# A change to a kernel

A Trainium2 kernel in raw Bass. Each change is traced through the code before it is run; then its result is given, and at the end why.

## The inputs

From the reference program:

~~~python
kernel_name = 'mk_dlrm_tower_d1_rec_r8_9862b5'
~~~

The reference program's inputs, by name, type and shape:

~~~text
dense_ctx: float32 [2048, 16]
ids: int32 [2048, 27]
tbl_0: float32 [125000, 128]
tbl_1: float32 [12500, 128]
tbl_2: float32 [12500, 128]
tbl_3: float32 [1250, 128]
tbl_4: float32 [1000, 128]
tbl_5: float32 [1000, 128]
tbl_6: float32 [12500, 128]
tbl_7: float32 [1000, 128]
tbl_8: float32 [12500, 128]
tbl_9: float32 [12500, 128]
tbl_10: float32 [1250, 128]
tbl_11: float32 [1000, 128]
tbl_12: float32 [1250, 128]
tbl_13: float32 [1000, 128]
tbl_14: float32 [1250, 128]
tbl_15: float32 [12500, 128]
tbl_16: float32 [1000, 128]
tbl_17: float32 [12500, 128]
tbl_18: float32 [1000, 128]
tbl_19: float32 [1250, 128]
tbl_20: float32 [1250, 128]
tbl_21: float32 [1000, 128]
tbl_22: float32 [1000, 128]
tbl_23: float32 [1000, 128]
tbl_24: float32 [1250, 128]
tbl_25: float32 [1000, 128]
tbl_26: float32 [1000, 128]
W_top1: float32 [367, 512]
b_top1: float32 [512]
W_top2: float32 [512, 256]
b_top2: float32 [256]
W_top3: float32 [256, 1]
~~~

## The kernel

This version passes the check below.

~~~python
import concourse.bass as bass
from concourse import mybir
from contextlib import ExitStack
BATCH = 2048
FEATURES = 27
TABLE_ROWS = [125000, 12500, 12500, 1250, 1000, 1000, 12500, 1000, 12500, 12500, 1250, 1000, 1250, 1000, 1250, 12500,
              1000, 12500, 1000, 1250, 1250, 1000, 1000, 1000, 1250, 1000, 1000]
DIM = 128
DENSE = 16
HIDDEN1 = 512
HIDDEN2 = 256
P = 128
N_LOOKUP = 8
LOOKUP_ROWS = min(TABLE_ROWS)
LOOKUP = [f for f in range(FEATURES) if TABLE_ROWS[f] == LOOKUP_ROWS][:N_LOOKUP]
GATHER = [f for f in range(FEATURES) if f not in LOOKUP]
PART_ROWS = 8
LOOKUP_PARTS = LOOKUP_ROWS // PART_ROWS
ORDER = GATHER + LOOKUP
CHUNK = 256
N_CHUNKS = BATCH // CHUNK
GROUP = 4
LANE = CHUNK // GROUP
HALVES = CHUNK // P
COLS = GROUP * FEATURES
PAIRS = 2
PAIR_USED = GROUP // PAIRS * FEATURES
PAIR_COLS = 64
USED_COLS = PAIR_COLS + PAIR_USED
DIST = (FEATURES - 1) // 2
N_TILE = FEATURES // 3
PAIR_ROWS = N_TILE * DIST
DENSE_ROWS = (P - PAIR_ROWS, DENSE - (P - PAIR_ROWS), 0)
K_ROWS = tuple(PAIR_ROWS + d for d in DENSE_ROWS)
F_PER_SLOT = 4
SLOTS = [list(range(f, min(f + F_PER_SLOT, len(GATHER)))) for f in range(0, len(GATHER), F_PER_SLOT)]
N_GATHERS = HALVES * len(SLOTS)
T_PER_BANK = 4
N_GRAMS = LANE // T_PER_BANK
X_ROWS = FEATURES + DIST
UNIT_ROWS = 4
UNITS_PER_TABLE = PART_ROWS // UNIT_ROWS
N_UNITS = N_LOOKUP * UNITS_PER_TABLE
UNIT_RING = 4
LOOKUP_BANKS = 2
GATHER_BANKS = 2
STAGES = 4
FIRST_RATIO = 1.4
TABLES_AHEAD = 2
def first_order():
    order, gathers = [], 0
    for k in range(2 * N_LOOKUP):
        order.append((("lookup0", "lookup1")[k // N_LOOKUP], k % N_LOOKUP))
        while gathers < N_GATHERS and (gathers + 2) * FIRST_RATIO <= k + 1:
            order.append(("gather", gathers))
            gathers += 1
    return order + [("gather", k) for k in range(gathers, N_GATHERS)]
def step_order(with_gather, with_lookup):
    order = []
    gathers = iter(range(N_GATHERS))
    def gather():
        k = next(gathers, None)
        if with_gather and k is not None:
            order.append(("gather", k))
    for b in range(N_GRAMS):
        order.append(("gram", b))
        if b % 5 == 4:
            gather()
    mlp = {N_LOOKUP - 3: "layer1", N_LOOKUP - 2: "layer2", N_LOOKUP - 1: "layer3"}
    for k in range(N_LOOKUP):
        if with_lookup:
            order.append(("lookup", k))
        if k in mlp:
            order.append((mlp[k], 0))
        gather()
    return order
def dlrm_tower(nc, dense_t, ids, lookup_ids, tables, w1, b1, w2, b2, w3, y_out):
    fp32, fp32r, i32 = mybir.dt.float32, mybir.dt.float32r, mybir.dt.int32
    ALU, ACT = mybir.AluOpType, mybir.ActivationFunctionType
    o1_tiles, o2_tiles = HIDDEN1 // P, HIDDEN2 // P
    with ExitStack() as ctx:
        def sbuf(name, shape, dt=fp32):
            return ctx.enter_context(nc.sbuf_tensor(name, shape, dt))
        def psum(name):
            return ctx.enter_context(nc.psum_tensor(name, [P, 512], fp32))
        def semaphore(name):
            return ctx.enter_context(nc.semaphore(name))
        x_dram = nc.dram_tensor("gram_dram", [X_ROWS, FEATURES, GROUP, LANE], fp32, kind="Internal").ap()
        identity = sbuf("identity", [P, P])
        index = [sbuf(f"index{p}", [P, HALVES, FEATURES], i32) for p in range(2)]
        rows = [sbuf(f"rows{g}", [P, len(SLOTS[g]) * DIM]) for g in range(len(SLOTS))]
        table_hi = sbuf("table_hi", [LOOKUP_PARTS, N_LOOKUP, PART_ROWS, DIM], fp32r)
        table_lo = sbuf("table_lo", [LOOKUP_PARTS, N_LOOKUP, PART_ROWS, DIM], fp32r)
        row_number_int = sbuf("row_number_int", [P, PART_ROWS], i32)
        row_number = sbuf("row_number", [P, PART_ROWS])
        ids_all = sbuf("ids_all", [P, N_LOOKUP, CHUNK], i32)
        one_hot = [sbuf(f"one_hot{i}", [LOOKUP_PARTS, UNIT_ROWS, CHUNK], fp32r) for i in range(UNIT_RING)]
        emb = [sbuf(f"emb{p}", [P, LANE, PAIRS, PAIR_COLS]) for p in range(2)]
        gram = sbuf("gram", [P, PAIR_USED, LANE])
        z = sbuf("z", [P, 3, CHUNK])
        w1_sb = sbuf("w1_sb", [P, 3, HIDDEN1])
        w2_sb = sbuf("w2_sb", [P, o1_tiles, HIDDEN2])
        w3_sb = sbuf("w3_sb", [P, o2_tiles])
        b1_sb = sbuf("b1_sb", [P, o1_tiles])
        b2_sb = sbuf("b2_sb", [P, o2_tiles])
        h1 = sbuf("h1", [P, o1_tiles, CHUNK])
        h2 = sbuf("h2", [P, o2_tiles, CHUNK])
        y_sb = sbuf("y_sb", [1, CHUNK])
        gather_ps = [psum(f"gather_ps{i}") for i in range(GATHER_BANKS)]
        lookup_ps = [psum(f"lookup_ps{i}")[:, 0:CHUNK] for i in range(LOOKUP_BANKS)]
        gram_ps = [psum(f"gram_ps{i}") for i in range(2)]
        h1_ps = [psum(f"h1_ps{i}") for i in range(2)]
        h2_ps = h1_ps[1]
        y_ps = h1_ps[0][0:1, 0:CHUNK]
        weights_in = semaphore("weights_in")
        ident_zero = semaphore("ident_zero")
        consts_ready = semaphore("consts_ready")
        row_number_ready = semaphore("row_number_ready")
        stage_in = [semaphore(f"stage_in{i}") for i in range(STAGES)]
        table_hi_ready = semaphore("table_hi_ready")
        table_lo_ready = semaphore("table_lo_ready")
        pad_ready = semaphore("pad_ready")
        index_ready = [semaphore(f"index_ready{p}") for p in range(2)]
        rows_in = [semaphore(f"rows_in{g}") for g in range(len(SLOTS))]
        transposed = semaphore("transposed")
        gather_out = semaphore("gather_out")
        ids_ready = semaphore("ids_ready")
        unit_ready = semaphore("unit_ready")
        unit_free = semaphore("unit_free")
        lookup_out = semaphore("lookup_out")
        gram_full = semaphore("gram_full")
        gram_out_act = semaphore("gram_out_act")
        gram_out_dve = semaphore("gram_out_dve")
        x_written = semaphore("x_written")
        z_ready = semaphore("z_ready")
        l1_full = semaphore("l1_full")
        h1_ready = semaphore("h1_ready")
        l2_full = semaphore("l2_full")
        h2_ready = semaphore("h2_ready")
        l3_full = semaphore("l3_full")
        y_ready = semaphore("y_ready")
        y_stored = semaphore("y_stored")
        sp_passed = semaphore("sp_passed")
        pool_passed = semaphore("pool_passed")
        ROWS_FREE = len(SLOTS)
        GATHER_FREE = GATHER_BANKS
        LOOKUP_FREE = LOOKUP_BANKS
        GRAM_FREE = 2
        DMA_FREE = 16
        N_WEIGHTS = 7
        X_WRITES = 16 * 2 * GROUP
        Z_READS = 16 * 5
        def settle(engine):
            engine.sem_inc(sp_passed if engine is nc.sync else pool_passed, 1)
        def gram_block(q, b):
            return gram[64 * q:64 * q + PAIR_USED, :, b * T_PER_BANK:(b + 1) * T_PER_BANK]
        def gram_block_ps(q, b):
            src = gram_ps[b % 2][64 * q:64 * q + PAIR_USED, 0:T_PER_BANK * COLS]
            return src.rearrange("m (t c) -> m c t", c=COLS)[:, q * PAIR_USED:(q + 1) * PAIR_USED, :]
        def stage(i):
            flat = emb[1][:, :, :, :].rearrange("p t q c -> p (t q c)")
            return flat[0:LOOKUP_PARTS, i * PART_ROWS * DIM:(i + 1) * PART_ROWS * DIM]
        block = ctx.enter_context(nc.Block())
        @block.sync
        def _(sp):
            sp.sem_inc(x_written, DMA_FREE)
            sp.sem_inc(z_ready, DMA_FREE)
            sp.sem_inc(y_stored, DMA_FREE)
            def load_index(c, p):
                src = ids[bass.ds(c * CHUNK, CHUNK), :].rearrange("(h p) f -> p h f", p=P)
                sp.dma_start(index[p][:, :, :], src).then_inc(index_ready[p], 16)
            def load_ids(c):
                src = lookup_ids[:, bass.ds(c * CHUNK, CHUNK)]
                sp.dma_start(ids_all[:, :, :], src.partition_broadcast(P)).then_inc(ids_ready, 16)
            def load_table(k):
                src = tables[LOOKUP[k]].rearrange("(p r) d -> p (r d)", r=PART_ROWS)
                sp.dma_start(stage(k % STAGES), src).then_inc(stage_in[k % STAGES], 16)
            load_index(0, 0)
            load_ids(0)
            for k in range(STAGES):
                load_table(k)
            load_index(1, 1)
            for k in range(STAGES, N_LOOKUP):
                sp.wait_ge(table_hi_ready, k - STAGES + 1)
                sp.wait_ge(table_lo_ready, k - STAGES + 1)
                load_table(k)
            k0 = 0
            for k in range(3):
                sp.dma_start(w1_sb[0:K_ROWS[k], k, :], w1[k0:k0 + K_ROWS[k], :]).then_inc(weights_in, 16)
                k0 += K_ROWS[k]
            sp.dma_start(w2_sb[:, :, :], w2.rearrange("(k p) o -> p k o", p=P)).then_inc(weights_in, 16)
            sp.dma_start(w3_sb[:, :], w3).then_inc(weights_in, 16)
            sp.dma_start(b1_sb[:, :], b1).then_inc(weights_in, 16)
            sp.dma_start(b2_sb[:, :], b2).then_inc(weights_in, 16)
            sp.wait_ge(unit_ready, N_UNITS)
            load_ids(1)
            def step(c, p, prefetch):
                if prefetch:
                    sp.wait_ge(unit_ready, (c + 2) * N_UNITS)
                    settle(sp)
                    load_ids(c + 2)
                    sp.wait_ge(transposed, (c + 1) * N_GATHERS + ROWS_FREE)
                    settle(sp)
                    load_index(c + 2, p)
                sp.wait_ge(gram_out_act, (c + 1) * N_GRAMS + GRAM_FREE)
                sp.wait_ge(gram_out_dve, (c + 1) * N_GRAMS + GRAM_FREE)
                settle(sp)
                sp.wait_ge(z_ready, c * Z_READS + DMA_FREE)
                settle(sp)
                for s in range(GROUP):
                    r = 64 * (s // 2) + FEATURES * (s % 2)
                    cols = slice(FEATURES * (s % 2), FEATURES * (s % 2 + 1))
                    sp.dma_start(x_dram[0:FEATURES, :, s, :], gram[r:r + FEATURES, cols, :]
                                 ).then_inc(x_written, 16)
                    sp.dma_start(x_dram[FEATURES:X_ROWS, :, s, :], gram[r:r + DIST, cols, :]
                                 ).then_inc(x_written, 16)
                sp.wait_ge(l1_full, c + 1)
                sp.wait_ge(x_written, (c + 1) * X_WRITES + DMA_FREE)
                settle(sp)
                row = FEATURES * CHUNK
                for k in range(3):
                    n0 = k * N_TILE
                    src = bass.AP(x_dram.tensor, (n0 + 1) * row + n0 * CHUNK,
                                  [[row + CHUNK, N_TILE], [row, DIST], [1, CHUNK]])
                    sp.dma_start(z[0:PAIR_ROWS, k, :], src).then_inc(z_ready, 16)
                sp.dma_start(z[PAIR_ROWS:K_ROWS[0], 0, :],
                             dense_t[0:DENSE_ROWS[0], bass.ds(c * CHUNK, CHUNK)]).then_inc(z_ready, 16)
                sp.dma_start(z[PAIR_ROWS:K_ROWS[1], 1, :],
                             dense_t[DENSE_ROWS[0]:DENSE, bass.ds(c * CHUNK, CHUNK)]).then_inc(z_ready, 16)
                sp.wait_ge(y_ready, c + 2)
                settle(sp)
                sp.dma_start(y_out[bass.ds(c * CHUNK, CHUNK), :].rearrange("b o -> o b"),
                             y_sb[:, :]).then_inc(y_stored, 16)
            with sp.Fori(0, N_CHUNKS // 2 - 1) as i:
                step(i * 2, 0, True)
                step(i * 2 + 1, 1, True)
            step(N_CHUNKS - 2, 0, False)
            step(N_CHUNKS - 1, 1, False)
            sp.wait_ge(y_stored, 16 * N_CHUNKS + DMA_FREE)
        @block.gpsimd
        def _(pool):
            def gathers(c, p, use):
                pool.wait_ge(index_ready[p], (use + 1) * 16)
                settle(pool)
                for k in range(N_GATHERS):
                    h, g = divmod(k, len(SLOTS))
                    pool.wait_ge(transposed, c * N_GATHERS + k + 1)
                    settle(pool)
                    for j, n in enumerate(SLOTS[g]):
                        f = ORDER[n]
                        pool.indirect_dma_start(
                            rows[g][:, j * DIM:(j + 1) * DIM], None, tables[f],
                            bass.IndirectOffsetOnAxis(index[p][:, h, f:f + 1], 0)).then_inc(rows_in[g], 16)
            nc.gpsimd.iota(row_number_int[:, :], [[1, PART_ROWS]], base=0, channel_multiplier=PART_ROWS
                           ).then_inc(consts_ready, 1)
            nc.gpsimd.memset(identity[:, :], 0.0).then_inc(ident_zero, 1)
            pool.wait_ge(ident_zero, 1)
            nc.gpsimd.affine_select(out=identity[:, :], in_=identity[:, :], compare_op=ALU.not_equal, fill=1.0,
                                    base=0, pattern=[[-1, P]], channel_multiplier=1).then_inc(consts_ready, 1)
            with pool.Fori(0, N_CHUNKS // 2) as i:
                gathers(i * 2, 0, i)
                gathers(i * 2 + 1, 1, i)
        @block.tensor
        def _(pe):
            pe.sem_inc(transposed, ROWS_FREE)
            pe.sem_inc(unit_free, UNIT_RING)
            pe.sem_inc(l1_full, 1)
            def gather(c, k):
                g = k % len(SLOTS)
                pe.wait_ge(rows_in[g], (c * HALVES + k // len(SLOTS) + 1) * 16 * len(SLOTS[g]))
                pe.wait_ge(gather_out, c * N_GATHERS + k + 1)
                for j in range(len(SLOTS[g])):
                    last = nc.tensor.transpose(gather_ps[k % GATHER_BANKS][:, j * P:(j + 1) * P],
                                               rows[g][:, j * DIM:(j + 1) * DIM], identity[:, :])
                last.then_inc(transposed, 1)
            def lookup(c, k):
                pe.wait_ge(lookup_out, c * N_LOOKUP + k + 1)
                for u in range(UNITS_PER_TABLE):
                    unit = k * UNITS_PER_TABLE + u
                    pe.wait_ge(unit_ready, c * N_UNITS + unit + 1)
                    for r in range(UNIT_ROWS):
                        row = u * UNIT_ROWS + r
                        for table in (table_hi, table_lo):
                            last = nc.tensor.matmul(lookup_ps[k % LOOKUP_BANKS], table[:, k, row, :],
                                                    one_hot[unit % UNIT_RING][:, r, :],
                                                    start=(row == 0 and table is table_hi),
                                                    stop=(row == PART_ROWS - 1 and table is table_lo))
                    last.then_inc(unit_free, 1)
            def gram_bank(c, p, b):
                pe.wait_ge(gram_out_act, c * N_GRAMS + b + 1)
                pe.wait_ge(gram_out_dve, c * N_GRAMS + b + 1)
                for t in range(T_PER_BANK):
                    group = emb[p][:, b * T_PER_BANK + t, :, :]
                    last = nc.tensor.matmul(gram_ps[b % 2][0:USED_COLS, t * COLS:(t + 1) * COLS],
                                            group.rearrange("d q c -> d (q c)")[:, 0:USED_COLS],
                                            group[:, :, 0:PAIR_USED],
                                            start=True, stop=True)
                last.then_inc(gram_full, 1)
            def layer1(c):
                pe.wait_ge(z_ready, (c + 1) * Z_READS + DMA_FREE)
                pe.wait_ge(y_ready, c + 1)
                for o in range(o1_tiles):
                    for k in range(3):
                        last = nc.tensor.matmul(h1_ps[o // 2][:, (o % 2) * CHUNK:(o % 2 + 1) * CHUNK],
                                                w1_sb[0:K_ROWS[k], k, o * P:(o + 1) * P], z[0:K_ROWS[k], k, :],
                                                start=(k == 0), stop=(k == 2))
                last.then_inc(l1_full, 1)
            def layer2(c):
                pe.wait_ge(h1_ready, c + 1)
                for o in range(o2_tiles):
                    for k in range(o1_tiles):
                        last = nc.tensor.matmul(h2_ps[:, o * CHUNK:(o + 1) * CHUNK],
                                                w2_sb[:, k, o * P:(o + 1) * P], h1[:, k, :],
                                                start=(k == 0), stop=(k == o1_tiles - 1))
                last.then_inc(l2_full, 1)
            def layer3(c):
                pe.wait_ge(h2_ready, c + 1)
                for k in range(o2_tiles):
                    last = nc.tensor.matmul(y_ps, w3_sb[:, k:k + 1], h2[:, k, :],
                                            start=(k == 0), stop=(k == o2_tiles - 1))
                last.then_inc(l3_full, 1)
            def step(c, p, with_gather, with_lookup):
                pe.wait_ge(gather_out, (c + 1) * N_GATHERS + GATHER_FREE)
                pe.wait_ge(lookup_out, (c + 1) * N_LOOKUP + LOOKUP_FREE)
                for what, k in step_order(with_gather, with_lookup):
                    if what == "gram":
                        gram_bank(c, p, k)
                    elif what == "gather":
                        gather(c + 1, k)
                    elif what == "lookup":
                        lookup(c + 2, k)
                    elif what == "layer1":
                        layer1(c)
                    elif what == "layer2":
                        layer2(c)
                    else:
                        layer3(c)
            pe.wait_ge(consts_ready, 2)
            for what, k in first_order():
                if what == "gather":
                    gather(0, k)
                elif what == "lookup0":
                    pe.wait_ge(table_hi_ready, k + 1)
                    pe.wait_ge(table_lo_ready, k + 1)
                    lookup(0, k)
                else:
                    lookup(1, k)
            pe.wait_ge(pad_ready, 2)
            pe.wait_ge(weights_in, 16 * N_WEIGHTS)
            with pe.Fori(0, N_CHUNKS // 2 - 1) as i:
                step(i * 2, 0, True, True)
                step(i * 2 + 1, 1, True, True)
            step(N_CHUNKS - 2, 0, True, False)
            step(N_CHUNKS - 1, 1, False, False)
        @block.scalar
        def _(act):
            act.sem_inc(gather_out, GATHER_FREE)
            act.sem_inc(lookup_out, LOOKUP_FREE)
            act.sem_inc(gram_out_act, GRAM_FREE)
            act.sem_inc(y_ready, 1)
            def copy_gather(c, p, k):
                h, g = divmod(k, len(SLOTS))
                n0, n = SLOTS[g][0], len(SLOTS[g])
                act.wait_ge(transposed, c * N_GATHERS + k + 1 + ROWS_FREE)
                dst = emb[p][:, :, h, 0:PAIR_USED].rearrange("d t (s f) -> d f s t", f=FEATURES)
                nc.scalar.activation(dst[:, n0:n0 + n, :, :],
                                     gather_ps[k % GATHER_BANKS][:, 0:n * P].rearrange("d (f s t) -> d f s t", f=n, s=2),
                                     ACT.Copy).then_inc(gather_out, 1)
            def copy_lookup(c, p, k):
                act.wait_ge(unit_free, c * N_UNITS + (k + 1) * UNITS_PER_TABLE + UNIT_RING)
                dst = emb[p][:, :, :, 0:PAIR_USED].rearrange("d t q (s f) -> d f q s t", f=FEATURES)
                nc.scalar.activation(dst[:, len(GATHER) + k, :, :, :],
                                     lookup_ps[k % LOOKUP_BANKS].rearrange("d (q s t) -> d q s t", q=PAIRS, t=LANE),
                                     ACT.Copy).then_inc(lookup_out, 1)
            def relu1(c):
                act.wait_ge(l1_full, c + 2)
                for o in range(o1_tiles):
                    last = nc.scalar.activation(h1[:, o, :], h1_ps[o // 2][:, (o % 2) * CHUNK:(o % 2 + 1) * CHUNK],
                                                ACT.Relu, bias=b1_sb[:, o:o + 1])
                last.then_inc(h1_ready, 1)
            def relu2(c):
                act.wait_ge(l2_full, c + 1)
                for o in range(o2_tiles):
                    last = nc.scalar.activation(h2[:, o, :], h2_ps[:, o * CHUNK:(o + 1) * CHUNK],
                                                ACT.Relu, bias=b2_sb[:, o:o + 1])
                last.then_inc(h2_ready, 1)
            def copy_y(c):
                act.wait_ge(l3_full, c + 1)
                act.wait_ge(y_stored, c * 16 + DMA_FREE)
                nc.scalar.activation(y_sb[:, :], y_ps, ACT.Copy).then_inc(y_ready, 1)
            def step(c, p, with_gather, with_lookup):
                act.wait_ge(x_written, c * X_WRITES + DMA_FREE)
                for what, k in step_order(with_gather, with_lookup):
                    if what == "gram":
                        act.wait_ge(gram_full, c * N_GRAMS + k + 1)
                        nc.scalar.activation(gram_block(0, k), gram_block_ps(0, k), ACT.Copy
                                             ).then_inc(gram_out_act, 1)
                    elif what == "gather":
                        copy_gather(c + 1, 1 - p, k)
                    elif what == "lookup":
                        copy_lookup(c + 2, p, k)
                    elif what == "layer1":
                        relu1(c)
                    elif what == "layer2":
                        relu2(c)
                    else:
                        copy_y(c)
            def table_high(k):
                act.wait_ge(stage_in[k % STAGES], (k // STAGES + 1) * 16)
                nc.scalar.activation(table_hi[:, k, :, :].rearrange("p r d -> p (r d)"), stage(k % STAGES), ACT.Copy
                                     ).then_inc(table_hi_ready, 1)
            for what, k in first_order():
                if what == "gather":
                    copy_gather(0, 0, k)
                elif what == "lookup0":
                    for n in range(k + TABLES_AHEAD if k else 0, min(k + 1 + TABLES_AHEAD, N_LOOKUP)):
                        table_high(n)
                    copy_lookup(0, 0, k)
                else:
                    act.wait_ge(table_lo_ready, N_LOOKUP)
                    copy_lookup(1, 1, k)
            act.wait_ge(weights_in, 16 * N_WEIGHTS)
            with act.Fori(0, N_CHUNKS // 2 - 1) as i:
                step(i * 2, 0, True, True)
                step(i * 2 + 1, 1, True, True)
            step(N_CHUNKS - 2, 0, True, False)
            step(N_CHUNKS - 1, 1, False, False)
        @block.vector
        def _(dve):
            dve.sem_inc(gram_out_dve, GRAM_FREE)
            def unit(c, u):
                k, u0 = divmod(u, UNITS_PER_TABLE)
                dve.wait_ge(unit_free, c * N_UNITS + u + 1)
                for r in range(UNIT_ROWS):
                    row = u0 * UNIT_ROWS + r
                    last = nc.vector.tensor_scalar(one_hot[u % UNIT_RING][:, r, :], ids_all[0:LOOKUP_PARTS, k, :],
                                                   row_number[0:LOOKUP_PARTS, row:row + 1], None, ALU.is_equal)
                last.then_inc(unit_ready, 1)
            nc.vector.memset(emb[0][:, :, :, PAIR_USED:], 0.0).then_inc(pad_ready, 1)
            dve.wait_ge(consts_ready, 1)
            nc.vector.tensor_copy(row_number[:, :], row_number_int[:, :]).then_inc(row_number_ready, 1)
            dve.wait_ge(row_number_ready, 1)
            dve.wait_ge(ids_ready, 16)
            for k in range(N_LOOKUP):
                dve.wait_ge(table_hi_ready, k + 1)
                nc.vector.tensor_tensor(table_lo[:, k, :, :].rearrange("p r d -> p (r d)"), stage(k % STAGES),
                                        table_hi[:, k, :, :].rearrange("p r d -> p (r d)").bitcast(fp32),
                                        ALU.subtract).then_inc(table_lo_ready, 1)
                for u in range(UNITS_PER_TABLE):
                    unit(0, k * UNITS_PER_TABLE + u)
            dve.wait_ge(table_lo_ready, N_LOOKUP)
            nc.vector.memset(emb[1][:, :, :, PAIR_USED:], 0.0).then_inc(pad_ready, 1)
            dve.wait_ge(ids_ready, 2 * 16)
            for u in range(N_UNITS):
                unit(1, u)
            def step(c, with_lookup):
                dve.wait_ge(x_written, c * X_WRITES + DMA_FREE)
                for b in range(N_GRAMS):
                    dve.wait_ge(gram_full, c * N_GRAMS + b + 1)
                    nc.vector.tensor_copy(gram_block(1, b), gram_block_ps(1, b)).then_inc(gram_out_dve, 1)
                    if with_lookup and b >= N_GRAMS - UNIT_RING:
                        if b == N_GRAMS - UNIT_RING:
                            dve.wait_ge(ids_ready, (c + 3) * 16)
                        unit(c + 2, b - (N_GRAMS - UNIT_RING))
                if with_lookup:
                    for u in range(UNIT_RING, N_UNITS):
                        unit(c + 2, u)
            with dve.Fori(0, N_CHUNKS // 2 - 1) as i:
                step(i * 2, True)
                step(i * 2 + 1, True)
            step(N_CHUNKS - 2, False)
            step(N_CHUNKS - 1, False)
def layer1_row_order():
    order, dense = [], FEATURES * (FEATURES - 1) // 2
    for k in range(3):
        for n in range(k * N_TILE, (k + 1) * N_TILE):
            for distance in range(1, DIST + 1):
                m = (n + distance) % FEATURES
                hi, lo = max(ORDER[n], ORDER[m]), min(ORDER[n], ORDER[m])
                order.append(hi * (hi - 1) // 2 + lo)
        order += list(range(dense, dense + DENSE_ROWS[k]))
        dense += DENSE_ROWS[k]
    return order
def kernel(**inputs):
    import numpy as np
    import concourse.bacc as bacc
    from concourse.bass_utils import run_bass_kernel_spmd
    def columns(v):
        return np.ascontiguousarray(np.asarray(v).reshape(-1, P).T)
    nc = bacc.Bacc("TRN2", target_bir_lowering=False, num_devices=1)
    arrays = {
        "dense_t": np.ascontiguousarray(np.asarray(inputs["dense_ctx"]).T),
        "ids": np.asarray(inputs["ids"]),
        "lookup_ids": np.ascontiguousarray(np.asarray(inputs["ids"]).T[LOOKUP]),
        "w1": np.ascontiguousarray(np.asarray(inputs["W_top1"])[layer1_row_order()]),
        "b1": columns(inputs["b_top1"]),
        "w2": np.asarray(inputs["W_top2"]),
        "b2": columns(inputs["b_top2"]),
        "w3": columns(inputs["W_top3"]),
    }
    for f in range(FEATURES):
        arrays[f"tbl_{f}"] = np.asarray(inputs[f"tbl_{f}"])
    aps = {k: nc.dram_tensor(k, v.shape, mybir.dt.from_np(v.dtype), kind="ExternalInput").ap()
           for k, v in arrays.items()}
    y = nc.dram_tensor("y", (BATCH, 1), mybir.dt.float32, kind="ExternalOutput").ap()
    dlrm_tower(nc, aps["dense_t"], aps["ids"], aps["lookup_ids"], [aps[f"tbl_{f}"] for f in range(FEATURES)],
               aps["w1"], aps["b1"], aps["w2"], aps["b2"], aps["w3"], y)
    result = run_bass_kernel_spmd(nc, [arrays], core_ids=[0])
    return result.results[0]["y"]
~~~

## The check

Each version is built for the chip and then run in the instruction-level simulator with its race detector on. The run must end, and the outputs must be finite and agree with the reference within bounds. A version can fail by a data race, a semaphore race, a deadlock, NaN or inf, wrong values, a read of memory that it has not written, or a refusal by the build. The simulator fills memory that was never written with NaN and refuses most reads of bytes that still belong to an earlier tile. The race detector takes semaphore waits and drains, with what follows from them, as order. Queue order serves between TensorE's matmuls and transposes, except in the row-tile case below; on another engine it does not order a compute instruction's write after an earlier compute instruction's read, whatever the distance. It also counts as data races, when nothing orders them, two engines on one PSUM bank and 32-partition quadrant, reads included; two matmuls from different row tiles of one tiling mode into one bank and quadrant; and two Pool instructions in which different Q7 cores both read or both write the same 16 partitions, the cores being counted from each operand's start partition. A wait on an engine's compute instruction covers its earlier compute instructions. Most reads of SBUF or PSUM bytes last written under another tensor's name are refused, padding included.

## Change 1, to the kernel above

~~~diff
--- before.py
+++ after.py
@@ -23,13 +23,11 @@
 LANE = CHUNK // GROUP
 HALVES = CHUNK // P
 COLS = GROUP * FEATURES
-PAIRS = 2
-PAIR_USED = GROUP // PAIRS * FEATURES
-PAIR_COLS = 64
-USED_COLS = PAIR_COLS + PAIR_USED
+QUAD = 32
+USED_COLS = (GROUP - 1) * QUAD + FEATURES
 DIST = (FEATURES - 1) // 2
-N_TILE = FEATURES // 3
-PAIR_ROWS = N_TILE * DIST
+N_TILES = (9, 9, 8)
+PAIR_ROWS = 9 * DIST
 DENSE_ROWS = (P - PAIR_ROWS, DENSE - (P - PAIR_ROWS), 0)
 K_ROWS = tuple(PAIR_ROWS + d for d in DENSE_ROWS)
 F_PER_SLOT = 4
@@ -37,7 +35,6 @@
 N_GATHERS = HALVES * len(SLOTS)
 T_PER_BANK = 4
 N_GRAMS = LANE // T_PER_BANK
-X_ROWS = FEATURES + DIST
 UNIT_ROWS = 4
 UNITS_PER_TABLE = PART_ROWS // UNIT_ROWS
 N_UNITS = N_LOOKUP * UNITS_PER_TABLE
@@ -85,7 +82,7 @@
             return ctx.enter_context(nc.psum_tensor(name, [P, 512], fp32))
         def semaphore(name):
             return ctx.enter_context(nc.semaphore(name))
-        x_dram = nc.dram_tensor("gram_dram", [X_ROWS, FEATURES, GROUP, LANE], fp32, kind="Internal").ap()
+        x_dram = nc.dram_tensor("gram_dram", [FEATURES, FEATURES, GROUP, LANE], fp32, kind="Internal").ap()
         identity = sbuf("identity", [P, P])
         index = [sbuf(f"index{p}", [P, HALVES, FEATURES], i32) for p in range(2)]
         rows = [sbuf(f"rows{g}", [P, len(SLOTS[g]) * DIM]) for g in range(len(SLOTS))]
@@ -95,8 +92,8 @@
         row_number = sbuf("row_number", [P, PART_ROWS])
         ids_all = sbuf("ids_all", [P, N_LOOKUP, CHUNK], i32)
         one_hot = [sbuf(f"one_hot{i}", [LOOKUP_PARTS, UNIT_ROWS, CHUNK], fp32r) for i in range(UNIT_RING)]
-        emb = [sbuf(f"emb{p}", [P, LANE, PAIRS, PAIR_COLS]) for p in range(2)]
-        gram = sbuf("gram", [P, PAIR_USED, LANE])
+        emb = [sbuf(f"emb{p}", [P, LANE, GROUP, QUAD]) for p in range(2)]
+        gram = sbuf("gram", [GROUP * QUAD, FEATURES, LANE])
         z = sbuf("z", [P, 3, CHUNK])
         w1_sb = sbuf("w1_sb", [P, 3, HIDDEN1])
         w2_sb = sbuf("w2_sb", [P, o1_tiles, HIDDEN2])
@@ -148,17 +145,18 @@
         GRAM_FREE = 2
         DMA_FREE = 16
         N_WEIGHTS = 7
-        X_WRITES = 16 * 2 * GROUP
-        Z_READS = 16 * 5
+        X_WRITES = 16 * GROUP
+        Z_READS = 16 * 6
         def settle(engine):
             engine.sem_inc(sp_passed if engine is nc.sync else pool_passed, 1)
-        def gram_block(q, b):
-            return gram[64 * q:64 * q + PAIR_USED, :, b * T_PER_BANK:(b + 1) * T_PER_BANK]
-        def gram_block_ps(q, b):
-            src = gram_ps[b % 2][64 * q:64 * q + PAIR_USED, 0:T_PER_BANK * COLS]
-            return src.rearrange("m (t c) -> m c t", c=COLS)[:, q * PAIR_USED:(q + 1) * PAIR_USED, :]
+        def copy_grams(copy, b, samples, done):
+            for sample in samples:
+                r = slice(QUAD * sample, QUAD * (sample + 1))
+                src = gram_ps[b % 2][r, 0:T_PER_BANK * COLS].rearrange("m (t s n) -> m s n t", s=GROUP, n=FEATURES)
+                last = copy(gram[r, :, b * T_PER_BANK:(b + 1) * T_PER_BANK], src[:, sample, :, :])
+            last.then_inc(done, 1)
         def stage(i):
-            flat = emb[1][:, :, :, :].rearrange("p t q c -> p (t q c)")
+            flat = emb[1][:, :, :, :].rearrange("p t s f -> p (t s f)")
             return flat[0:LOOKUP_PARTS, i * PART_ROWS * DIM:(i + 1) * PART_ROWS * DIM]
         block = ctx.enter_context(nc.Block())
         @block.sync
@@ -202,31 +200,28 @@
                     sp.wait_ge(transposed, (c + 1) * N_GATHERS + ROWS_FREE)
                     settle(sp)
                     load_index(c + 2, p)
-                sp.wait_ge(gram_out_act, (c + 1) * N_GRAMS + GRAM_FREE)
-                sp.wait_ge(gram_out_dve, (c + 1) * N_GRAMS + GRAM_FREE)
+                sp.wait_ge(z_ready, c * Z_READS + DMA_FREE)
+                sp.wait_ge(l1_full, c + 1)
                 settle(sp)
-                sp.wait_ge(z_ready, c * Z_READS + DMA_FREE)
-                settle(sp)
-                for s in range(GROUP):
-                    r = 64 * (s // 2) + FEATURES * (s % 2)
-                    cols = slice(FEATURES * (s % 2), FEATURES * (s % 2 + 1))
-                    sp.dma_start(x_dram[0:FEATURES, :, s, :], gram[r:r + FEATURES, cols, :]
-                                 ).then_inc(x_written, 16)
-                    sp.dma_start(x_dram[FEATURES:X_ROWS, :, s, :], gram[r:r + DIST, cols, :]
-                                 ).then_inc(x_written, 16)
-                sp.wait_ge(l1_full, c + 1)
-                sp.wait_ge(x_written, (c + 1) * X_WRITES + DMA_FREE)
-                settle(sp)
-                row = FEATURES * CHUNK
-                for k in range(3):
-                    n0 = k * N_TILE
-                    src = bass.AP(x_dram.tensor, (n0 + 1) * row + n0 * CHUNK,
-                                  [[row + CHUNK, N_TILE], [row, DIST], [1, CHUNK]])
-                    sp.dma_start(z[0:PAIR_ROWS, k, :], src).then_inc(z_ready, 16)
                 sp.dma_start(z[PAIR_ROWS:K_ROWS[0], 0, :],
                              dense_t[0:DENSE_ROWS[0], bass.ds(c * CHUNK, CHUNK)]).then_inc(z_ready, 16)
                 sp.dma_start(z[PAIR_ROWS:K_ROWS[1], 1, :],
                              dense_t[DENSE_ROWS[0]:DENSE, bass.ds(c * CHUNK, CHUNK)]).then_inc(z_ready, 16)
+                sp.wait_ge(gram_out_act, (c + 1) * N_GRAMS + GRAM_FREE)
+                sp.wait_ge(gram_out_dve, (c + 1) * N_GRAMS + GRAM_FREE)
+                settle(sp)
+                for s in range(GROUP):
+                    sp.dma_start(x_dram[:, :, s, :], gram[QUAD * s:QUAD * s + FEATURES, :, :]
+                                 ).then_inc(x_written, 16)
+                sp.wait_ge(x_written, (c + 1) * X_WRITES + DMA_FREE)
+                settle(sp)
+                diagonal = (FEATURES + 1) * CHUNK
+                for k in range(3):
+                    src = bass.AP(x_dram.tensor, sum(N_TILES[:k]) * diagonal + CHUNK,
+                                  [[diagonal, N_TILES[k]], [CHUNK, DIST], [1, CHUNK]])
+                    sp.dma_start(z[0:N_TILES[k] * DIST, k, :], src).then_inc(z_ready, 16)
+                src = bass.AP(x_dram.tensor, (DIST + 1) * CHUNK, [[diagonal, DIST], [1, CHUNK]])
+                sp.dma_start(z[N_TILES[2] * DIST:PAIR_ROWS, 2, :], src).then_inc(z_ready, 16)
                 sp.wait_ge(y_ready, c + 2)
                 settle(sp)
                 sp.dma_start(y_out[bass.ds(c * CHUNK, CHUNK), :].rearrange("b o -> o b"),
@@ -292,8 +287,8 @@
                 for t in range(T_PER_BANK):
                     group = emb[p][:, b * T_PER_BANK + t, :, :]
                     last = nc.tensor.matmul(gram_ps[b % 2][0:USED_COLS, t * COLS:(t + 1) * COLS],
-                                            group.rearrange("d q c -> d (q c)")[:, 0:USED_COLS],
-                                            group[:, :, 0:PAIR_USED],
+                                            group.rearrange("d s f -> d (s f)")[:, 0:USED_COLS],
+                                            group[:, :, 0:FEATURES],
                                             start=True, stop=True)
                 last.then_inc(gram_full, 1)
             def layer1(c):
@@ -362,15 +357,14 @@
                 h, g = divmod(k, len(SLOTS))
                 n0, n = SLOTS[g][0], len(SLOTS[g])
                 act.wait_ge(transposed, c * N_GATHERS + k + 1 + ROWS_FREE)
-                dst = emb[p][:, :, h, 0:PAIR_USED].rearrange("d t (s f) -> d f s t", f=FEATURES)
-                nc.scalar.activation(dst[:, n0:n0 + n, :, :],
+                dst = emb[p][:, :, 2 * h:2 * h + 2, n0:n0 + n].rearrange("d t s f -> d f s t")
+                nc.scalar.activation(dst,
                                      gather_ps[k % GATHER_BANKS][:, 0:n * P].rearrange("d (f s t) -> d f s t", f=n, s=2),
                                      ACT.Copy).then_inc(gather_out, 1)
             def copy_lookup(c, p, k):
                 act.wait_ge(unit_free, c * N_UNITS + (k + 1) * UNITS_PER_TABLE + UNIT_RING)
-                dst = emb[p][:, :, :, 0:PAIR_USED].rearrange("d t q (s f) -> d f q s t", f=FEATURES)
-                nc.scalar.activation(dst[:, len(GATHER) + k, :, :, :],
-                                     lookup_ps[k % LOOKUP_BANKS].rearrange("d (q s t) -> d q s t", q=PAIRS, t=LANE),
+                dst = emb[p][:, :, :, len(GATHER) + k].rearrange("d t s -> d s t")
+                nc.scalar.activation(dst, lookup_ps[k % LOOKUP_BANKS].rearrange("d (s t) -> d s t", s=GROUP),
                                      ACT.Copy).then_inc(lookup_out, 1)
             def relu1(c):
                 act.wait_ge(l1_full, c + 2)
@@ -393,8 +387,7 @@
                 for what, k in step_order(with_gather, with_lookup):
                     if what == "gram":
                         act.wait_ge(gram_full, c * N_GRAMS + k + 1)
-                        nc.scalar.activation(gram_block(0, k), gram_block_ps(0, k), ACT.Copy
-                                             ).then_inc(gram_out_act, 1)
+                        copy_grams(nc.scalar.copy, k, (0, 1), gram_out_act)
                     elif what == "gather":
                         copy_gather(c + 1, 1 - p, k)
                     elif what == "lookup":
@@ -436,7 +429,7 @@
                     last = nc.vector.tensor_scalar(one_hot[u % UNIT_RING][:, r, :], ids_all[0:LOOKUP_PARTS, k, :],
                                                    row_number[0:LOOKUP_PARTS, row:row + 1], None, ALU.is_equal)
                 last.then_inc(unit_ready, 1)
-            nc.vector.memset(emb[0][:, :, :, PAIR_USED:], 0.0).then_inc(pad_ready, 1)
+            nc.vector.memset(emb[0][:, :, :, FEATURES:], 0.0).then_inc(pad_ready, 1)
             dve.wait_ge(consts_ready, 1)
             nc.vector.tensor_copy(row_number[:, :], row_number_int[:, :]).then_inc(row_number_ready, 1)
             dve.wait_ge(row_number_ready, 1)
@@ -449,7 +442,7 @@
                 for u in range(UNITS_PER_TABLE):
                     unit(0, k * UNITS_PER_TABLE + u)
             dve.wait_ge(table_lo_ready, N_LOOKUP)
-            nc.vector.memset(emb[1][:, :, :, PAIR_USED:], 0.0).then_inc(pad_ready, 1)
+            nc.vector.memset(emb[1][:, :, :, FEATURES:], 0.0).then_inc(pad_ready, 1)
             dve.wait_ge(ids_ready, 2 * 16)
             for u in range(N_UNITS):
                 unit(1, u)
@@ -457,7 +450,7 @@
                 dve.wait_ge(x_written, c * X_WRITES + DMA_FREE)
                 for b in range(N_GRAMS):
                     dve.wait_ge(gram_full, c * N_GRAMS + b + 1)
-                    nc.vector.tensor_copy(gram_block(1, b), gram_block_ps(1, b)).then_inc(gram_out_dve, 1)
+                    copy_grams(nc.vector.tensor_copy, b, (2, 3), gram_out_dve)
                     if with_lookup and b >= N_GRAMS - UNIT_RING:
                         if b == N_GRAMS - UNIT_RING:
                             dve.wait_ge(ids_ready, (c + 3) * 16)
@@ -473,11 +466,13 @@
 def layer1_row_order():
     order, dense = [], FEATURES * (FEATURES - 1) // 2
     for k in range(3):
-        for n in range(k * N_TILE, (k + 1) * N_TILE):
-            for distance in range(1, DIST + 1):
-                m = (n + distance) % FEATURES
-                hi, lo = max(ORDER[n], ORDER[m]), min(ORDER[n], ORDER[m])
-                order.append(hi * (hi - 1) // 2 + lo)
+        n0 = sum(N_TILES[:k])
+        elements = [n * (FEATURES + 1) + d for n in range(n0, n0 + N_TILES[k]) for d in range(1, DIST + 1)]
+        if k == 2:
+            elements += [n * (FEATURES + 1) + DIST + 1 for n in range(DIST)]
+        for m, n in (divmod(e, FEATURES) for e in elements):
+            hi, lo = max(ORDER[n], ORDER[m]), min(ORDER[n], ORDER[m])
+            order.append(hi * (hi - 1) // 2 + lo)
         order += list(range(dense, dense + DENSE_ROWS[k]))
         dense += DENSE_ROWS[k]
     return order
~~~

### Trace

1. The hunks, in order.
- Constants: `QUAD = 32`, `USED_COLS = 3*32+27 = 123`, `N_TILES = (9, 9, 8)`, `PAIR_ROWS = 117`; `X_ROWS` goes.
- `x_dram` becomes [27,27,4,64]; `emb` becomes [128,64,4,32]; `gram` becomes [128,27,64].
- `X_WRITES = 64`, `Z_READS = 96`. `copy_grams` replaces `gram_block` and `gram_block_ps`.
- SP step: the dense loads move ahead of the gram waits, with four gram stores and four z pair reads.
- PE: the Gram operands are regrouped with 123 stationary columns.
- ACT: new destinations for gather and lookup copies; Gram samples 0 and 1 are copied.
- DVE: pad memsets from column 27; Gram samples 2 and 3 are copied.
- `layer1_row_order` follows the new pair order.

2. Space. `emb` was 64*2*64*4 = 32768 B per partition and is 64*4*32*4 = 32768 B now. `gram` shrinks from 13824 B to 6912 B. PSUM keeps eight one-bank tensors. Nothing grows.

3. Does `stage(i)` still fit in `emb[1]`? Its flat row is 8192 elements and four stages use 4096. The ACT side waits `table_lo_ready` at 8 before `copy_lookup(1, 1, k)`, and the DVE waits the same value before its pad memset. Each low-part subtraction follows the high-part read through `table_hi_ready`. The aliases are ordered.

4. Are the gather and lookup destinations right? For h=0, group 0, the destination is `emb[p][:, :, 0:2, 0:4]` turned to [128,4,2,64]; the PSUM source is 4*2*64 = 512 columns in (f s t). For h=1 the samples are 2 and 3. The last slot group has SLOTS[4] = 16..18, n=3, and 384 source columns. Lookup k=7 writes feature 19+7 = 26 with [128,4,64] on both sides. Shapes and sample numbering agree, and features 0 to 26 are all covered.

5. The matmul. Moving data is [128,4,27], 108 columns, and t=3 ends at column 432, within 512. The stationary slice holds flat columns 0..122. Its columns 27..31, 59..63 and 91..95 are pads, zeroed by the memset of `FEATURES:` before `pe.wait_ge(pad_ready, 2)`. The operands are initialised. Output partitions are 0..122 of `gram_ps[b % 2]`.

6. Which partitions do the copies read? `r = slice(QUAD * sample, QUAD * (sample + 1))` gives 0..31, 32..63, 64..95 and 96..127. For samples 0, 1 and 2 all 32 rows were written by the matmul, the last five as zeros from the pads. For sample 3, rows 96..122 were written. Who writes 123..127? `gram_ps0` and `gram_ps1` have one writer, the matmul above, whose output is `[0:USED_COLS]` = `[0:123]`. No memset and no other matmul names these banks: gather, lookup, h1, h2 and y use other tensors.

7. Could the written-bit rule cover rows 123..127? The Trainium skill's PSUM page says that a matmul sets bits for the whole 32-partition quadrant but leaves the data of the inactive partitions untouched. So at chunk 0, b=0, the DVE `tensor_copy` for sample 3 reads five PSUM rows over 108 columns' worth of its sample slice (columns 81..107 of each t) that hold the initial fill. The same occurs for b=1 in the other bank and for every later block. `gram_full` orders the copy after the matmul, but orders no data into those rows.

8. Would that fill reach `y`? The store takes `gram[QUAD * s:QUAD * s + FEATURES]`, for s=3 rows 96..122. Rows 123..127 of `gram` stay behind. The output is therefore unaffected; the fault is the read itself, which the check lists as a failure.

9. Copy order. ACT handles quadrants 0 and 1, DVE quadrants 2 and 3, so the same bank is shared only over distinct quadrants. Only the second copy increments, and a wait on it covers the first. PE waits for both counts at b+1 with an initial 2, so reuse of a bank waits for block b-2. No bank conflict follows.

10. SP. At c=0, `z_ready` is 16 and `l1_full` is 1, so the dense loads may start. At c=1 they require `z_ready` 112, six DMAs done, and `l1_full` 2, so layer1(0) has finished reading z. PE waits for (c+1)*96+16, the full total, so early dense increments cannot stand in for pair reads. The x stores of chunk c follow the `z_ready` wait that covers the previous x reads. ACT and DVE wait for `x_written` c*64+16 before overwriting `gram`. These counts close.

11. Pair order. For n=0..25, e = 28n+d with d=1..13 gives differences 1..13, and wrapped entries give row n+1 with differences 15..26; e at most 713, below 729. The extra read gives difference 14 for n=0..12. The total is 117+117+104+13 = 351 = 27*26/2. The z destinations 0..103 and 104..116 for k=2 tile 117 rows, and `layer1_row_order` decodes the same e values. The Gram matrix is symmetric, so values are right.

12. Weighing. Synchronisation, shapes, space and arithmetic close. What remains is certain on every schedule: the first sample 3 copy in chunk 0 reads PSUM partitions 123..127, which no instruction writes. The forecast is a stop on a read of never-written memory; the same bytes being NaN fill makes a NaN report the nearest alternative.

Verdict before the run: it reads memory that it has not written, or goes out of bounds (chance of passing: 14 in 100).

### Result

The version read memory that it had not written, or went out of bounds.

~~~text
RuntimeError: Attempt to read data for psum tensor gram_ps0 (id: 5) accessed memory that's partially uninitialized
~~~

## Trying a fix

Steps 6 and 7 found it: `gram_ps0` is partially uninitialised at partitions 123..127, read by the sample 3 copy; `gram_ps1` follows. A repair must read only written rows. Shortening `r` to `FEATURES` rows serves both banks and keeps exactly what the stores use.

~~~diff
--- before.py
+++ after.py
@@ -152,5 +152,5 @@
         def copy_grams(copy, b, samples, done):
             for sample in samples:
-                r = slice(QUAD * sample, QUAD * (sample + 1))
+                r = slice(QUAD * sample, QUAD * sample + FEATURES)
                 src = gram_ps[b % 2][r, 0:T_PER_BANK * COLS].rearrange("m (t s n) -> m s n t", s=GROUP, n=FEATURES)
                 last = copy(gram[r, :, b * T_PER_BANK:(b + 1) * T_PER_BANK], src[:, sample, :, :])
~~~

The copies now read partitions 0..26, 32..58, 64..90 and 96..122, all inside the matmul's 0..122, and write just the `gram` rows that the stores read. Start partitions, quadrants, semaphore counts and space stay as they were. The remaining risk is a second fault in the moved dense loads or the diagonal reads, hidden because the run stopped earlier; their counts and pair order close on recounting. Chance of passing: 91 in 100.

The patched version passed the check.

The pass confirms that no read of unwritten memory remains for the check and that no second fault showed in that run; the patched version was not run on a chip. The patch cures the fault for the check by dropping the read itself, adds no wait, and gives up only copying each block's unused last rows. Setting `USED_COLS` to `GROUP * QUAD` would be another place, since the memsets from `FEATURES:` zero those pads too.

## Why change 1 failed

The Trainium skill's PSUM page adds that a matmul leaves the data of a quadrant's inactive partitions untouched. Before the change, `64 * q:64 * q + PAIR_USED` ended at row 117, inside the matmul's 118 output rows.

On a chip. Only the checker objects to this; by the code and the pages no harm to the result on a chip follows (not run).

The trace in hindsight. The forecast was right. Step 6 decided it by setting the copy's rows against the matmul's output rows, and step 7 ruled out cover from the quadrant-wide bits. The stop settles only the unwritten read. The synchronisation and pair order of steps 9 to 11 are supported by the patched version, which keeps those lines and changes only the slice, though no run tested them alone. Step 8, that the stray rows never reach `y`, holds by the store lines and was not run.

To carry over. When a PSUM copy is widened to whole 32-partition blocks, compare the last block's end with the matmul's output rows: zero pads between blocks are written, but the rows after the last stationary column are not.
